# A change to a kernel

A Trainium2 kernel in raw Bass for eight cores. Each change is traced through the code before it is run; then its result is given, and at the end why.

## The inputs

The reference program's inputs, by name, type and shape, before any split over the cores:

~~~text
L0_attn_x: float32 [4, 1024, 128]
L0_attn_ln_w: float32 [128]
L0_attn_ln_b: float32 [128]
L0_attn_W_in: float32 [128, 512]
L0_attn_conv_w: float32 [256, 1, 4]
L0_attn_conv_b: float32 [256]
L0_attn_W_xproj: float32 [256, 136]
L0_attn_W_dt: float32 [8, 256]
L0_attn_b_dt: float32 [256]
L0_attn_A_log: float32 [256, 64]
L0_attn_D: float32 [256]
L0_attn_W_out: float32 [256, 128]
L0_ffn_wqkv: float32 [2, 128, 1536]
L0_ffn_q_scale: float32 [2, 64]
L0_ffn_k_scale: float32 [2, 64]
L0_ffn_wo: float32 [2, 512, 128]
L0_ffn_ln_g: float32 [2, 128]
L0_ffn_ln_b: float32 [2, 128]
L0_ffn_w1: float32 [2, 128, 682]
L0_ffn_b1: float32 [2, 682]
L0_ffn_w2: float32 [2, 341, 128]
L0_ffn_b2: float32 [2, 128]
L0_c: float32 [4, 128]
L0_wmod: float32 [128, 768]
~~~

## The kernel

This version passes the check below. Parts that the changes do not touch are left out, as marked.

~~~python
from contextlib import ExitStack
import numpy as np
import concourse.bass as bass
from concourse import mybir
F32 = mybir.dt.float32
BF16 = mybir.dt.bfloat16
ALU = mybir.AluOpType
ACT = mybir.ActivationFunctionType
AX = mybir.AxisListType.X
P = 128
BATCHES = 4
CORES = 8
PARTS = CORES // BATCHES
L = 1024
BANK = 512
NC2 = L // BANK
D = 128
HALVES = 2
DI = HALVES * P
NS = 64
TAPS = 4
RANK = D // 16
GRP = 32
NG = 2 * NS // GRP
LAYERS = 2
HEADS = 8
DH = 64
WIN = 64
PAIRS = HEADS // 2
INNER = HEADS * DH
HID = int(D * 4 * 2 / 3)
FB = 3
FROWS = [min(P, HID - P * f) for f in range(FB)]
OWN = 9 * WIN
REACH = LAYERS * (WIN + 2)
HALO = 4
LIVE = OWN + HALO
WARM = L - LIVE
OFF = L - OWN
LW = LIVE // NC2
KEPT = L - OWN
assert OWN - REACH + HALO >= KEPT and LIVE % NC2 == 0
AW = OWN + WIN
CW = AW // NC2
A0 = L - AW
NWIN = OWN // WIN
CWIN = CW // WIN
ATILES = AW // P
BLOCKS = 2 * PAIRS
SQUARES = 2 * PAIRS
STEPS = NC2 * BLOCKS
CCOLS = [(WIN - HALO, CW), (CW, AW)]
FCOLS = [(WIN, CW), (CW, AW)]
TILES = BANK // P
T_BLOCKS = 4
T_PAIRS = T_BLOCKS // 2
TURNED = T_BLOCKS * P
UPRIGHT = LIVE - TURNED
T0 = L - TURNED
ROWS_B = 4
C_PIECES = 8
C_PIECE = NS // C_PIECES
EARLY = (BANK - HALVES * UPRIGHT) // HALVES
STATES = 3
WARM_UPS = 12
TURNS = 4
DA_BANK = 4
HT_BANK = 3
SPANS = [(0, slice(0, BANK)), (0, slice(BANK, L)), (1, slice(0, L))]
UP_BANK = 2
EPS = 1e-5
GELU = "gelu_and_others"
EXP = "exp_and_others"
LOG = "natural_log"
SILU = "silu_and_others"
LOG_EXP = "natural_log_exp_and_others"
LN2 = float(np.log(2.0))
NORM_SHIFT = 20
LN_SLACK = 2e-7
class Steps:
    def __init__(self, eng, sem):
        self.eng, self.sem, self.k = eng, sem, 0
    def done(self, inst):
        inst.then_inc(self.sem, 1)
        self.k += 1
        return self.k
    def wait(self, k=None):
        self.eng.wait_ge(self.sem, self.k if k is None else k)
FFN_IN_ATTN = {7: [("wo", 0, 0)], 8: [("dev", 0, 0)], 9: [("var", 0, 0)], 11: [("norm", 0, 0)]}
FFN_BETWEEN = [[("ag", 0, 0), ("wo", 1, 0), ("ag", 0, 1), ("ag", 0, 2), ("dev", 1, 0), ("w2", 0, 0), ("var", 1, 0)],
               [("ag", 0, 0), ("wo", 1, 0), ("ag", 0, 1), ("dev", 1, 0), ("ag", 0, 2), ("var", 1, 0), ("w2", 0, 0)]]
FFN_IN_PROJ = {0: [("norm", 1, 0)], 1: [("ag", 1, 0)], 3: [("ag", 1, 1)], 4: [("ag", 1, 2)], 6: [("w2", 1, 0)]}
VALUES_AT = {8: (0, 1), 9: (2,), 10: (3,), 11: (4,)}
ACT_NORM_AT = 8
DVE_NORM_AT = {9: (0, 1), 10: (2, 3)}
QUERY_NORMS_AT = 12
INV_AT = {12: (0, 1), 13: (2, 3)}
SCALED_AT = {13: (0, 1), 14: (2, 3)}
LATE_INV_AT = {1: range(0, 4)}
PREPARE_AT = range(11, 17)
WO_BANKS = (5, 4)
W2_BANKS = (3, 5)
def row_banks(ch, f, last):
    return (0, 1) if f == 1 and (ch == 0 or last) else (6, 7)
VECS = {"ln_w": 1, "ln_b": 1, "c": 1, "flag": 1, "conv_b": HALVES, "b_dt": HALVES, "D": HALVES, "qk": 4 * LAYERS,
        "ln_g": LAYERS, "ln_b2": LAYERS, "b2": LAYERS, "b1": 2 * FB * LAYERS}
def adaln_block(nc, x, vecs, W_in, conv_w, W_xproj, W_dt, A_log, W_out, wqkv, wo, w1, w2, wmod,
                k_ident, k_centre, k_heads, k_spread, k_mask, k_tables, out):
    b_rows = nc.dram_tensor("b_rows", (NS, L), F32, kind="Internal").ap()
    c_rows = nc.dram_tensor("c_rows", (NS, UPRIGHT), F32, kind="Internal").ap()
    with ExitStack() as ctx:
        def sb(name, shape, dt=F32):
            return ctx.enter_context(nc.sbuf_tensor(name, shape, dt))
        def sem(name):
            return ctx.enter_context(nc.semaphore(name))
        ps = ctx.enter_context(nc.psum_tensor("ps", [P, 8, BANK], F32))
        def banks(first, n=NC2, rows=slice(0, P)):
            return ps[rows, first:first + n, :].rearrange("p a b -> p (a b)")
        ident = sb("ident", [P, P])
        ident16 = sb("ident16", [P, P], BF16)
        centre = sb("centre", [P, P])
        mean_col = sb("mean_col", [P, 1])
# ... lines 123 to 144 left out
        unhead = sb("unhead", [P, P])
        mask = sb("mask", [P, 2, BANK], BF16)
        ARENA = 35700
        arena = sb("arena", [P, ARENA])
        used = [0]
        def carve(n):
            a = arena[:, used[0]:used[0] + n]
            used[0] += n
            assert used[0] <= ARENA, used[0]
            return a
        def carve3(a, n):
            return carve(a * n).rearrange("p (a n) -> p a n", a=a)
# ... lines 157 to 165 left out
        A = carve3(HALVES, NS)
# ... lines 167 to 191 left out
        LN_WIDTHS = (BANK, BANK, CW)
        N_SCALED = 6
        def decay(m):
            return banks(DA_BANK + NC2 * m)
        def blocks_of(width):
            return [min(c, width - P) for c in range(0, width, P)]
        def pair_of(k):
            return slice(2 * k, 2 * k + 2)
        def layer_weights(take):
            return {"qkv": take(3 * INNER), "rot": take(2 * INNER), "o": take(PAIRS * D), "1": take(2 * HID),
                    "2": take(FB * D), "tables": take(4 * AW)}
# ... lines 203 to 205 left out
        def take_first(n):
            taken[0] += n
            return first_weights[:, taken[0] - n:taken[0]]
# ... lines 209 to 232 left out
        fdev, fsq = lnB[:, 0:CW], lnB[:, BANK:BANK + CW]
        names = """consts_in centre_in x0_in x1_in vecs_in warm_up mod_in mamba_in attn_in silu_c mod_ps mod_sb consts_ok prep_ok a_ok
            ln_dev ln_sq ln_var_ps ln_eps ln_rstd ln_bc ln_kept hres_ok gate_ok xn_ok xi_ps conv_ok xc_ps z_ps u_ok zs_ok
            wxt_ps wxt_ok wstep_ps wstep_ok bc_ps bc_ok b_out c_out dt_ps sp_abs sp_y sp_t sp_relu sp_ok du_ok up_free up_acc
            ct_ps ct_ok dbu_ok dbp_ok tail_ok da_ok h_ok hc_ok y_acc ht_ps ht_ok yt_acc y_up gated gated_t back_ps gated_up
            mix_ps x1_ok batch_ok
            ident16_ok qbd_ok w0_in w1_in w0_ok w1_ok hs_ok v_ps v_ok v_moved qk_ps sq_ok ss_ps halves_ok raw_ok
            norm_log norm_exp norm_min inv_ps qcol_ps q_ok k_ok
            sim_ps max_ok exp_ok sum_ok rsum_ok prob_ok pt_ps pt_ok o_ps o_ok wo_ps attn_ok fs_ok
# ... lines 242 to 256 left out
        def layer_loads(l):
            full = (FB - 1) * P
            return [(w_qkv[l], wqkv[l]), (tables[l], k_tables),
                    (w_o[l], wo[l].rearrange("(a p) n -> p a n", p=P)), (w_1[l], w1[l]),
                    (w_2[l][:, 0:FB - 1, :], w2[l, 0:full].rearrange("(a p) n -> p a n", p=P)),
                    (w_2[l][0:FROWS[-1], FB - 1, :], w2[l, full:HID])]
        N_LOADS = len(layer_loads(0))
        weights_in, weights_ok = [s["w0_in"], s["w1_in"]], [s["w0_ok"], s["w1_ok"]]
        def head_halves(w):
            return w[:, 0:2 * INNER].rearrange("p (h a d) -> p h a d", a=2, d=DH // 2)
        def table(act, name):
            act.sem_inc(s["marks"], 1)
            act.preload_act_table_set(name)
# ... lines 270 to 278 left out
            for dst, src in layer_loads(0):
                sp.dma_start(dst, src).then_inc(weights_in[0], 16)
            sp.dma_start(heads[:], k_heads).then_inc(s["consts_in"], 16)
            def b_load(G):
                sp.dma_start(B_row[G % ROWS_B], b_rows[G:G + 1].broadcast_to([P, L])).then_inc(b_in[G % ROWS_B], 16)
            sp.wait_ge(s["bc_ok"], NC2)
            sp.dma_start(b_rows, bc[0:NS]).then_inc(s["b_out"], 16)
            sp.dma_start(c_rows, bc[NS:2 * NS, WARM:T0]).then_inc(s["c_out"], 16)
            sp.wait_ge(s["b_out"], 16)
            def c_load(k):
                states = slice(k * C_PIECE, (k + 1) * C_PIECE)
                sp.dma_start(C_up[:, states, :], c_rows[states].unsqueeze(0).broadcast_to([P, C_PIECE, UPRIGHT]))\
                    .then_inc(c_in[k], 16)
            for G in range(2):
                b_load(G)
            sp.wait_ge(s["c_out"], 16)
            c_load(0)
            for G in range(2, ROWS_B):
                b_load(G)
            for G in range(ROWS_B, NS):
                sp.wait_ge(s["dbu_ok"], G - ROWS_B + 1)
                sp.wait_ge(s["dbp_ok"], HALVES * (G - ROWS_B + 1))
                b_load(G)
                if G % C_PIECE == ROWS_B and G // C_PIECE + 1 < C_PIECES:
                    c_load(G // C_PIECE + 1)
            sp.wait_ge(s["batch_ok"], NC2)
            for dst, src in layer_loads(1):
                sp.dma_start(dst, src).then_inc(weights_in[1], 16)
            for l in range(LAYERS):
                sp.wait_ge(s["v_ok"], ATILES * (l + 1) + 2)
                sp.dma_start(vtok[0:WIN, 1:NWIN:2, :], vtok[WIN:P, 0:NWIN - 1:2, :]).then_inc(s["v_moved"], 16)
                sp.dma_start(vtok[WIN:P, 1:NWIN:2, :], vtok[0:WIN, 2:NWIN:2, :]).then_inc(s["v_moved"], 16)
            for ch, (c0, c1) in enumerate(FCOLS):
                sp.wait_ge(s["end_ok"], ch + 1)
                sp.dma_start(out[:, c0 - WIN:c1 - WIN], xT[:, A0 + c0:A0 + c1]).then_inc(s["stored"], 16)
            sp.wait_ge(s["stored"], 16 * NC2)
        @block.tensor
        def _(pe):
            def variances(bank, squares, t0, width):
                for t, c in enumerate(blocks_of(width)):
                    mm = pe.matmul(ps[:, bank, t:t + 1], squares[:, t0 + c:t0 + c + P], mean_col[:], start=True, stop=True)
                return mm
            def on_all_rows(bank, ch, width):
                for t in range(len(blocks_of(width))):
                    n = min(P, width - t * P)
                    mm = pe.matmul(ps[:, bank, t * P:t * P + n], rstd[:, ch, t:t + 1].broadcast_to([P, P]),
                                   ident[:, P - n:], start=True, stop=True)
                return mm
            def deviations(src, waits):
                for ch in range(NC2):
                    pe.wait_ge(*waits[ch])
                    x_ch = src(ch)
                    pe.matmul(ps[:, 4 + ch, 0:x_ch.shape[1]], centre[:], x_ch, start=True, stop=True)\
                        .then_inc(s["ln_dev"], 1)
            def ln_variances(q):
                for ch in range(NC2):
                    pe.wait_ge(s["ln_sq"], NC2 * q + ch + 1)
                    variances(6 + ch, lnB, ch * BANK, LN_WIDTHS[q]).then_inc(s["ln_var_ps"], 1)
            def ln_roots(q):
                for ch in range(NC2):
                    pe.wait_ge(s["ln_rstd"], NC2 * q + ch + 1)
                    on_all_rows(6 + ch, ch, LN_WIDTHS[q]).then_inc(s["ln_bc"], 1)
            def chunk(ap, ch, width=BANK, first=0):
                return ap[:, first + ch * width:first + (ch + 1) * width]
            for name in ("pt_ps", "o_ps"):
                pe.sem_inc(s[name], 2)
            pe.wait_ge(s["warm_up"], 1)
            for k in range(WARM_UPS):
                pe.matmul(ps[:, 7, :], warm_tile[:, 0:P], warm_tile, start=True, stop=True)
            pe.wait_ge(s["centre_in"], 16)
            deviations(lambda ch: chunk(xT, ch), [(x_in[ch], 16) for ch in range(NC2)])
            ln_variances(0)
            pe.wait_ge(s["silu_c"], 1)
            pe.wait_ge(s["mod_in"], 16 * len(mod_loads))
            for j in range(6):
                mm = pe.matmul(ps[:, 0, j:j + 1], wmod_s[:, j * D:(j + 1) * D], silu_c[:], start=True, stop=True)
            mm.then_inc(s["mod_ps"], 1)
            ln_roots(0)
            deviations(lambda ch: chunk(hres, ch), [(s["hres_ok"], ch + 1) for ch in range(NC2)])
            ln_variances(1)
            ln_roots(1)
            pe.wait_ge(s["mamba_in"], 16 * len(mamba_loads))
            for m in range(HALVES):
                mm = pe.transpose(ps[0:RANK, 0, m * P:(m + 1) * P], w_x[:, m, 0:RANK], ident[:])
            mm.then_inc(s["wxt_ps"], 1)
            def step_weights():
                pe.wait_ge(s["wxt_ok"], 1)
                for m in range(HALVES):
                    mm = pe.matmul(ps[:, 1, m * DI:(m + 1) * DI], w_xT[:, m * P:(m + 1) * P], w_dt[0:RANK, :],
                                   start=True, stop=True, skip_group_check=True)
                mm.then_inc(s["wstep_ps"], 1)
            pe.wait_ge(s["prep_ok"], 1)
            for ch in range(NC2):
                pe.wait_ge(s["xn_ok"], ch + 1)
                pe.matmul(ps[:, 2 + ch, :], w_in[:, P:DI], chunk(xn, ch, first=TAPS - 1), start=True, stop=True)\
                    .then_inc(s["xi_ps"], 1)
                if ch == 0:
                    step_weights()
            pe.wait_ge(s["wstep_ok"], 1)
            for ch in range(NC2):
                for k in range(TAPS):
                    mm = pe.matmul(ps[:, ch, :], w_taps[:, k, :], chunk(xn, ch, first=k),
                                   start=(k == 0), stop=(k == TAPS - 1))
                mm.then_inc(s["xc_ps"], 1)
            pe.wait_ge(s["conv_ok"], 1)
            def raw_steps(m, ch):
                for k in (1, 0):
                    mm = pe.matmul(ps[:, 2 - 2 * m + ch, :], w_step[:, k, m * P:(m + 1) * P], chunk(u[:, k, :], ch),
                                   start=(k == 1), stop=(k == 0), skip_group_check=True)
                return mm
            pe.wait_ge(s["u_ok"], 2)
            raw_steps(0, 0).then_inc(s["dt_ps"], 1)
            pe.wait_ge(s["u_ok"], 3)
            raw_steps(0, 1).then_inc(s["dt_ps"], 1)
            raw_steps(1, 0)
            raw_steps(1, 1).then_inc(s["dt_ps"], 1)
            def bc_rows(ch):
                for m in range(HALVES):
                    mm = pe.matmul(ps[:, 4 + ch, :], w_x[:, m, RANK:], chunk(u[:, m, :], ch),
                                   start=(m == 0), stop=(m == HALVES - 1))
                mm.then_inc(s["bc_ps"], 1)
            pe.wait_ge(s["ln_kept"], NC2 * 2)
            for ch in range(NC2):
                bc_rows(ch)
            pe.wait_ge(s["ln_bc"], NC2 * 2)
            pe.wait_ge(s["xn_ok"], NC2)
            for b in range(T_BLOCKS):
                block_of = slice(TAPS - 1 + T0 + b * P, TAPS - 1 + T0 + (b + 1) * P)
                mm = pe.matmul(ps[:, 6 + b // 2, b % 2 * DI:(b % 2 + 1) * DI], xn[:, block_of], w_in[:, DI:],
                               start=(b % 2 == 0), stop=True, skip_group_check=True)
            mm.then_inc(s["z_ps"], 1)
            pe.wait_ge(s["bc_ok"], NC2)
            for m in range(HALVES):
                mm = pe.matmul(ps[:, 4, m * UPRIGHT:(m + 1) * UPRIGHT], w_in[:, DI + m * P:DI + (m + 1) * P],
                               xn[:, TAPS - 1 + WARM:TAPS - 1 + T0], start=(m == 0), stop=True, skip_group_check=True)
            mm.then_inc(s["z_ps"], 1)
            for b in range(T_BLOCKS):
                for m in range(HALVES):
                    mm = pe.matmul(ps[:, 5, b * NS:(b + 1) * NS], u[:, m, T0 + b * P:T0 + (b + 1) * P],
                                   w_x[:, m, RANK + NS:], start=(b == 0 and m == 0), stop=(m == HALVES - 1),
                                   skip_group_check=True)
            mm.then_inc(s["ct_ps"], 1)
            pe.wait_ge(s["up_free"], 1)
            for m in range(HALVES):
                mm = pe.matmul(ps[:, UP_BANK, m * UPRIGHT:(m + 1) * UPRIGHT], diagD[:, m, :], u[:, m, WARM:T0],
                               start=(m == 0), stop=False, skip_group_check=True)
            mm.then_inc(s["up_acc"], 1)
            pe.wait_ge(s["up_free"], HALVES)
            for b in range(T_BLOCKS):
                for m in range(HALVES):
                    mm = pe.matmul(ps[:, b // 2, b % 2 * DI + m * P:b % 2 * DI + (m + 1) * P],
                                   u[:, m, T0 + b * P:T0 + (b + 1) * P], diagD[:, m, :],
                                   start=(b % 2 == 0 and m == 0), stop=False, skip_group_check=True)
            mm.then_inc(s["y_acc"], 1)
            def turn_pair(G, k):
                bank = ps[:, HT_BANK if G < NS - 1 or k == 0 else 6, :]
                pe.wait_ge(s["h_ok"], HALVES * (G + 1))
                if G or k:
                    if G < NS - 1 or k == 0:
                        pe.wait_ge(s["ht_ok"], T_PAIRS * G + k)
                for b in range(2):
                    for m in range(HALVES):
                        tokens = slice(UPRIGHT + (2 * k + b) * P, UPRIGHT + (2 * k + b + 1) * P)
                        mm = pe.transpose(bank[:, b * DI + m * P:b * DI + (m + 1) * P], hst[G % STATES][:, m, tokens],
                                          ident[:])
                mm.then_inc(s["ht_ps"], 1)
            def sum_pair(G, k):
                pe.wait_ge(s["ht_ok"], T_PAIRS * G + k + 1)
                pe.matmul(ps[:, k, :], ident[:], turned_C[(T_PAIRS * G + k) % TURNS], start=False, stop=False,
                          skip_group_check=True).then_inc(s["yt_acc"], 1)
            def sum_upright(G):
                pe.wait_ge(s["hc_ok"], G + 1)
                pe.wait_ge(s["dbu_ok"], min(G + 5, NS))
                pe.matmul(ps[:, UP_BANK, 0:HALVES * UPRIGHT], ident[:], up_C[G % 2].rearrange("p a n -> p (a n)"),
                          start=False, stop=False, skip_group_check=True).then_inc(s["y_up"], 1)
            for G in range(NS):
                turn_pair(G, 0)
                if G:
                    sum_pair(G - 1, 1)
                    sum_upright(G - 1)
                turn_pair(G, 1)
                sum_pair(G, 0)
            sum_pair(NS - 1, 1)
            sum_upright(NS - 1)
            pe.wait_ge(s["h_ok"], HALVES * NS)
            for k in range(T_PAIRS):
                pe.wait_ge(s["gated_t"], k + 1)
                for b in range(2):
                    for m in range(HALVES):
                        mm = pe.transpose(ps[:, 7 - 4 * k, m * DI + b * P:m * DI + (b + 1) * P],
                                          gated_t[:, 2 * k + b, m * P:(m + 1) * P], ident[:])
                mm.then_inc(s["back_ps"], 1)
            for ch in range(NC2):
                pe.wait_ge(s["gated"], ch + 1)
                if ch == 0:
                    pe.wait_ge(s["gated_up"], 1)
                for m in range(HALVES):
                    mm = pe.matmul(ps[:, 4 + ch, 0:LW], w_out[:, m, :], chunk(zs[:, m, :], ch, LW),
                                   start=(m == 0), stop=(m == HALVES - 1))
                mm.then_inc(s["mix_ps"], 1)
            deviations(lambda ch: chunk(xT, ch, CW, A0), [(s["x1_ok"], ch + 1) for ch in range(NC2)])
            ln_variances(2)
            ln_roots(2)
            def project(l, st):
                ch, j = st // BLOCKS, st % BLOCKS
                c0, c1 = CCOLS[ch]
                col = (j // PAIRS) * INNER + (j % PAIRS) * P
                if j == 0:
                    pe.wait_ge(s["hs_ok"], NC2 * l + ch + 1)
                if j == 1 and l:
                    pe.wait_ge(s["f_out"], NC2 * (l - 1) + ch + 2)
                pe.wait_ge(s["halves_ok"], STEPS * l + st + 1)
                bank = 2 * (st % 2)
                pe.matmul(ps[:, bank, 0:c1 - c0], w_qkv[l][:, col:col + P], hs[:, c0:c1], start=True, stop=True)
                pe.matmul(ps[:, bank + 1, 0:c1 - c0], w_rot[l][:, col:col + P], hs[:, c0:c1],
                          start=True, stop=True).then_inc(s["qk_ps"], 1)
            def values(l, t):
                n = ATILES * l + t
                pe.wait_ge(s["v_ok"], n + 1)
                pe.matmul(ps[:, 6 + n % 2, :], hs[:, t * P:(t + 1) * P], w_qkv[l][:, 2 * INNER:],
                          start=True, stop=True).then_inc(s["v_ps"], 1)
            def norms(l, st):
                ch, kind = st // BLOCKS, st % BLOCKS // PAIRS
                first = st - st % PAIRS
                pe.wait_ge(s["sq_ok"], STEPS * l + first + PAIRS + 2)
                width = CCOLS[ch][1] - CCOLS[ch][0]
                for hp in range(PAIRS):
                    mm = pe.matmul(ps[hp * GRP:(hp + 1) * GRP, 4 + ch, 0:width], heads[:, kind, :],
                                   qsq[:, (first + hp) % SQUARES, 0:width], start=(kind == 0), stop=(kind == 1),
                                   skip_group_check=True)
                mm.then_inc(s["ss_ps"], 1)
            def query_norms(l, ch):
                pe.wait_ge(s["norm_min"], NC2 * l + ch + 1)
                c0 = CCOLS[ch][0]
                for w in range(max(ch * CWIN, 1), (ch + 1) * CWIN):
                    cols = slice(w * WIN - c0, (w + 1) * WIN - c0)
                    for h in range(2):
                        mm = pe.matmul(ps[h * DH:(h + 1) * DH, 4 + ch, w % CWIN * PAIRS:(w % CWIN + 1) * PAIRS],
                                       ninv[:, cols], ident[:, h:P:GRP],
                                       start=True, stop=True)
                mm.then_inc(s["qcol_ps"], 1)
            def inverse(l, f):
                ch, hp = f // PAIRS, f % PAIRS
                pe.wait_ge(s["norm_min"], NC2 * l + ch + 1)
                rows = slice(hp * GRP, (hp + 1) * GRP)
                if f > 1:
                    pe.wait_ge(s["k_ok"], NC2 * PAIRS * l + f)
                else:
                    pe.wait_ge(s["v_ok"], ATILES * (l + 1) + 2)
                width = CCOLS[ch][1] - CCOLS[ch][0]
                pe.matmul(ps[:, 6 + f % 2, 0:width], unhead[rows, :], ninv[rows, 0:width],
                          start=True, stop=True).then_inc(s["inv_ps"], 1)
            def scores(l, w):
                n = NWIN * l + w
                pe.wait_ge(s["exp_ok"], n + 1)
                if w < 2:
                    pe.wait_ge(s["halves_ok"], STEPS * l + STEPS - 2 + n % 2 + 3)
                if (w + 1) % CWIN in (0, 1):
                    pe.wait_ge(s["k_ok"], PAIRS * (NC2 * l + (w + 1) // CWIN + 1) + 1)
                pe.matmul(ps[:, n % 2, :], ident16[:], mask[:, min(w, 1), :], start=True, stop=False,
                          skip_group_check=True)
                for hp in range(PAIRS):
                    mm = pe.matmul(ps[:, n % 2, hp * P:(hp + 1) * P], qbd[:, hp, w + 1, :],
                                   kT[:, hp, w * WIN:(w + 2) * WIN], start=False, stop=True, skip_group_check=True)
                mm.then_inc(s["sim_ps"], 1)
            def turn(l, w):
                n = NWIN * l + w
                pe.wait_ge(s["prob_ok"], n + 3)
                pe.wait_ge(s["pt_ok"], n + 1)
                for hp in range(PAIRS):
                    mm = pe.transpose(ps[:, 2 + n % 2, hp * P:(hp + 1) * P], pr[:, n % 2, hp * P:(hp + 1) * P], ident[:])
                mm.then_inc(s["pt_ps"], 1)
            def weigh(l, w):
                n = NWIN * l + w
                pe.wait_ge(s["pt_ok"], n + 3)
                if w % 2:
                    pe.wait_ge(s["v_moved"], 32 * (l + 1))
                pe.wait_ge(s["o_ok"], n + 1)
                for hp in range(PAIRS):
                    for h in range(2):
                        head = slice(hp * P + h * DH, hp * P + (h + 1) * DH)
                        mm = pe.matmul(ps[h * DH:(h + 1) * DH, 4, hp * WIN:(hp + 1) * WIN], vtok[:, w, head],
                                       pT[:, n % 2, head], start=True, stop=True, skip_group_check=True)
                mm.then_inc(s["o_ps"], 1)
            def ffn(l, what, ch, f):
                K = NC2 * l + ch
                c0, c1 = FCOLS[ch]
                width = c1 - c0
                if what == "wo":
                    pe.wait_ge(s["o_ok"], NWIN * l + c1 // WIN)
                    if K and ch == 0:
                        pe.wait_ge(s["f_in"], K)
                    for hp in range(PAIRS):
                        mm = pe.matmul(ps[:, WO_BANKS[ch], 0:width], w_o[l][:, hp, :], oT[:, hp, c0 - WIN:c1 - WIN],
                                       start=(hp == 0), stop=(hp == PAIRS - 1))
                    mm.then_inc(s["wo_ps"], 1)
                if what == "dev":
                    pe.wait_ge(s["fs_ok"], K + 1)
                    if ch:
                        pe.wait_ge(s["f_in"], K)
                    else:
                        pe.wait_ge(s["attn_ok"], K + 1)
                    pe.matmul(ps[:, 5, 0:width], centre[:], fs[:, c0:c1], start=True, stop=True).then_inc(s["f_dev"], 1)
                if what == "var":
                    pe.wait_ge(s["f_sq"], K + 1)
                    pe.wait_ge(s["f_kept"], K + 1)
                    variances(5, fsq, 0, width).then_inc(s["f_var"], 1)
                if what == "norm":
                    pe.wait_ge(s["f_rstd"], K + 1)
                    on_all_rows(5, ch, width).then_inc(s["f_bc"], 1)
                if what == "ag":
                    rows, o = FROWS[f], f * P
                    a_bank, g_bank = row_banks(ch, f, l == LAYERS - 1)
                    pe.wait_ge(s["f_in"], K + 1)
                    if f == 0 and K:
                        if K <= NC2 * (LAYERS - 1):
                            pe.wait_ge(s["f_out"], K + 1)
                        else:
                            pe.wait_ge(s["end_ok"], K - NC2 * (LAYERS - 1))
                    apart = row_banks(ch, 1, l == LAYERS - 1) != row_banks(ch, 0, l == LAYERS - 1)
                    before = f - 1 if apart else f
                    if before > 0:
                        pe.wait_ge(s["ff_ok"], FB * K + before)
                    pe.matmul(ps[0:rows, a_bank, 0:width], w_1[l][:, o:o + rows], fin[:, c0:c1], start=True, stop=True)
                    pe.matmul(ps[0:rows, g_bank, 0:width], w_1[l][:, HID + o:HID + o + rows], fin[:, c0:c1],
                              start=True, stop=True).then_inc(s["ag_ps"], 1)
                if what == "w2":
                    for k, rows in enumerate(FROWS):
                        pe.wait_ge(s["ff_ok"], FB * K + k + 1)
                        mm = pe.matmul(ps[:, W2_BANKS[ch], 0:width], w_2[l][0:rows, k, :], abuf[0:rows, k, 0:width],
                                       start=(k == 0), stop=(k == FB - 1))
                    mm.then_inc(s["w2_ps"], 1)
            pe.wait_ge(s["attn_in"], 32)
            pe.wait_ge(s["consts_in"], 16)
            pe.wait_ge(s["ident16_ok"], 1)
            for l in range(LAYERS):
                pe.wait_ge(weights_in[l], 16 * N_LOADS)
                pe.wait_ge(weights_ok[l], N_SCALED)
                for st in range(STEPS + 1):
                    if st < STEPS:
                        project(l, st)
                    for f in INV_AT.get(st, ()):
                        inverse(l, f)
                    for t in VALUES_AT.get(st, ()):
                        values(l, t)
                    if st and st % PAIRS == 0:
                        norms(l, st - 1)
                    if st == QUERY_NORMS_AT:
                        query_norms(l, 0)
                    for piece in FFN_IN_PROJ.get(st, ()):
                        if l:
                            ffn(l - 1, *piece)
                scores(l, 0)
                for g in range(NWIN + 3):
                    if g + 1 < NWIN:
                        scores(l, g + 1)
                    if 2 <= g < NWIN + 2:
                        turn(l, g - 2)
                    for piece in FFN_IN_ATTN.get(g, ()):
                        ffn(l, *piece)
                    if g >= 3:
                        weigh(l, g - 3)
                    if g == min(LATE_INV_AT):
                        query_norms(l, 1)
                    for j in LATE_INV_AT.get(g, ()):
                        inverse(l, PAIRS + j)
                for piece in FFN_BETWEEN[l]:
                    ffn(l, *piece)
            for pieces in FFN_IN_PROJ.values():
                for piece in pieces:
                    ffn(LAYERS - 1, *piece)
        @block.scalar
        def _(act):
            own = Steps(act, s["act_step"])
            def ln_squares(q):
                width = LN_WIDTHS[q]
                for ch in range(NC2):
                    act.wait_ge(s["ln_dev"], NC2 * q + ch + 1)
                    act.activation(lnB[:, ch * BANK:ch * BANK + width], ps[:, 4 + ch, 0:width],
                                   ACT.Square).then_inc(s["ln_sq"], 1)
            def ln_eps(q):
                tiles = len(blocks_of(LN_WIDTHS[q]))
                for ch in range(NC2):
                    act.wait_ge(s["ln_var_ps"], NC2 * q + ch + 1)
                    act.activation(ln_var[:, ch, 0:tiles], ps[:, 6 + ch, 0:tiles], ACT.Identity, bias=epsv[:, 0:1]).then_inc(s["ln_eps"], 1)
            act.dma_start(centre[:], k_centre).then_inc(s["centre_in"], 16)
            act.dma_start(vec_s[:], vecs).then_inc(s["vecs_in"], 16)
            act.wait_ge(s["vecs_in"], 16)
            act.activation(silu_c[:], at["c"], ACT.Silu).then_inc(s["silu_c"], 1)
            act.wait_ge(s["consts_ok"], 1)
            for q in range(2):
                ln_squares(q)
                ln_eps(q)
            act.wait_ge(s["wxt_ps"], 1)
            act.copy(w_xT, ps[0:RANK, 0, 0:DI]).then_inc(s["wxt_ok"], 1)
            act.wait_ge(s["wstep_ps"], 1)
            act.copy(w_step.rearrange("p a n -> p (a n)"), ps[:, 1, 0:HALVES * DI]).then_inc(s["wstep_ok"], 1)
            for m, src, cols, ready in ((0, ps[:, 0, :], slice(0, BANK), (s["xc_ps"], 1)),
                                        (1, u[:, 1, :], slice(0, L), (s["conv_ok"], 1)),
                                        (0, ps[:, 1, :], slice(BANK, L), (s["xc_ps"], 2))):
                act.wait_ge(*ready)
                act.activation(u[:, m, cols], src, ACT.Silu, bias=at["conv_b"][:, m:m + 1]).then_inc(s["u_ok"], 1)
            table(act, EXP)
            for k, (m, cols) in enumerate(SPANS):
# ... lines 683 to 708 left out
            def decays(G, m):
                if G:
                    act.wait_ge(s["h_ok"], HALVES * (G - 1) + m + 1)
                act.activation(decay(m), steps[:, m, :], ACT.Exp, scale=A[:, m, G:G + 1]).then_inc(s["da_ok"], 1)
            def turned_outputs(G, k):
                n = T_PAIRS * G + k
                bank = ps[:, HT_BANK if G < NS - 1 or k == 0 else 6, :]
                act.wait_ge(s["ht_ps"], n + 1)
                if n >= TURNS:
                    act.wait_ge(s["yt_acc"], n - TURNS + 1)
                for b in range(2):
                    o = act.activation(turned_C[n % TURNS][:, b * DI:(b + 1) * DI], bank[:, b * DI:(b + 1) * DI], ACT.Copy,
                                       scale=C_cols[:, 2 * k + b, G:G + 1])
                o.then_inc(s["ht_ok"], 1)
# ... lines 723 to 744 left out
            def squares(l, st):
                n = STEPS * l + st
                act.wait_ge(s["qk_ps"], n + 1)
                if n >= SQUARES:
                    act.wait_ge(s["ss_ps"], (n - SQUARES) // PAIRS + 1)
                width = CCOLS[st // BLOCKS][1] - CCOLS[st // BLOCKS][0]
                act.activation(qsq[:, st % SQUARES, 0:width], ps[:, 2 * (st % 2), 0:width], ACT.Square).then_inc(s["sq_ok"], 1)
            def value_copy(l, t):
                n = ATILES * l + t
                act.wait_ge(s["v_ps"], n + 1)
                act.copy(vtok[:, 2 * t, :], ps[:, 6 + n % 2, :]).then_inc(s["v_ok"], 1)
            def norm_roots(l, ch):
                K, width = NC2 * l + ch, CCOLS[ch][1] - CCOLS[ch][0]
                act.wait_ge(s["ss_ps"], 2 * (K + 1))
                if K:
                    act.wait_ge(s["norm_min"], K)
                    act.wait_ge(s["qcol_ps"], K)
                    act.wait_ge(s["inv_ps"], PAIRS * K)
                act.activation(nlog[:, 0:width], ps[:, 4 + ch, 0:width], ACT.Ln, scale=float(2 ** NORM_SHIFT),
                               bias=epsv[:, 2:3]).then_inc(s["norm_log"], 1)
                act.wait_ge(s["norm_log"], K + 1)
                act.activation(ninv[:, 0:width], nlog[:, 0:width], ACT.Exp, scale=-0.5,
                               bias=epsv[:, 3:4]).then_inc(s["norm_exp"], 1)
            def exps(l, w):
                n = NWIN * l + w
                act.wait_ge(s["max_ok"], n + 1)
                act.wait_ge(s["prob_ok"], n + 1)
                for hp in range(PAIRS):
                    cols = slice(hp * P, (hp + 1) * P)
                    e = act.activation(ex[:, n % 2, cols], ps[:, n % 2, cols], ACT.Exp, bias=nmax[:, n % 2, hp:hp + 1],
                                       scale=qinv[:, w + 1, hp:hp + 1])
                e.then_inc(s["exp_ok"], 1)
            def turned(l, w):
                n = NWIN * l + w
                act.wait_ge(s["pt_ps"], n + 3)
                act.wait_ge(s["o_ps"], n + 1)
                act.copy(pT[:, n % 2, :], ps[:, 2 + n % 2, :]).then_inc(s["pt_ok"], 1)
            def ffn(l, what, ch, f):
                K = NC2 * l + ch
# ... lines 784 to 798 left out
            def prepare_weights(l, part):
                if part == 0:
                    act.wait_ge(weights_in[l], 16 * N_LOADS)
                if part < 2:
                    act.copy(head_halves(w_rot[l])[:, :, part, :], head_halves(w_qkv[l])[:, :, 1 - part, :])\
                        .then_inc(weights_ok[l], 1)
                else:
                    t = part - 2
                    act.activation(tables[l][:, t, :], tables[l][:, t, :], ACT.Copy, scale=qv[:, l, t:t + 1])\
                        .then_inc(weights_ok[l], 1)
# ... lines 809 to 842 left out
        def _(dve):
            own = Steps(dve, s["vec_step"])
            def ln_cols(q, ch):
                return slice(ch * BANK, ch * BANK + LN_WIDTHS[q])
            def ln_keep(q):
                width = LN_WIDTHS[q]
                for ch in range(NC2):
                    dve.wait_ge(s["ln_sq"], NC2 * q + ch + 1)
                    dve.tensor_copy(lnA[:, ln_cols(q, ch)], ps[:, 4 + ch, 0:width]).then_inc(s["ln_kept"], 1)
# ... lines 852 to 904 left out
            dve.sem_inc(s["prep_ok"], 1)
            dve.tensor_copy(ident16[:], ident[:]).then_inc(s["ident16_ok"], 1)
            ln_keep(1)
            ln_end(1, xn[:, TAPS - 1:], at["ln_w"], at["ln_b"], "xn_ok", off=OFF)
# ... lines 909 to 919 left out
            def series(k):
                m, cols = SPANS[k]
                y, t = spY[:, m, cols], spT[:, m, cols]
                dve.wait_ge(s["sp_t"], k + 1)
                own.done(dve.tensor_tensor(t, t, y, ALU.mult))
                own.wait()
                own.done(dve.scalar_tensor_tensor(t, t, -0.5, y, ALU.add, ALU.mult))
                own.wait()
                own.done(dve.scalar_tensor_tensor(t, t, 1.0, y, ALU.add, ALU.mult))
            def step_sizes(m):
                t = spT[:, m, :]
                dve.wait_ge(s["sp_ok"], m + 1)
                own.done(dve.scalar_tensor_tensor(t, spL[:, m, :], -LN_SLACK, t, ALU.add, ALU.max))
                own.wait()
                raw = banks(2 - 2 * m)
                dve.wait_ge(s["sp_relu"], m + 1)
                dve.tensor_tensor(delta_w[:, m, :], raw[:, 0:WARM], t[:, 0:WARM], ALU.add)
                own.done(dve.tensor_tensor(steps[:, m, WARM:], raw[:, WARM:], t[:, WARM:], ALU.add))
                own.wait()
                dve.sem_inc(s["up_free"], 1)
            def tails(m):
                last = WARM - 1
                dve.memset(steps[:, m, last:WARM], 0.0)
                dve.tensor_tensor_scan(steps[:, m, last - 1::-1], epsv[:, 1:2].broadcast_to([P, last]),
                                       delta_w[:, m, last:0:-1], 0.0, ALU.mult, ALU.add).then_inc(s["tail_ok"], 1)
            def step_inputs(m):
                for d, first, last in ((delta_w[:, m, :], 0, WARM), (steps[:, m, WARM:OFF], WARM, OFF)):
                    dve.scalar_tensor_tensor(du[:, m, first:last], d, at["flag"], u[:, m, first:last], ALU.mult, ALU.mult)
                dve.tensor_tensor(du[:, m, OFF:], steps[:, m, OFF:], u[:, m, OFF:], ALU.mult).then_inc(s["du_ok"], 1)
# ... lines 949 to 962 left out
            def early(G):
                dve.wait_ge(b_in[G % ROWS_B], 16 * (G // ROWS_B + 1))
                if G == 2:
                    dve.wait_ge(s["y_acc"], 1)
                if G > 4:
                    dve.wait_ge(s["y_up"], G - 4)
                row = B_row[G % ROWS_B][:, 0:EARLY].unsqueeze(1).broadcast_to([P, HALVES, EARLY])
                dve.tensor_tensor(dBu[G % 3][:, :, 0:EARLY], du_ps, row, ALU.mult).then_inc(s["dbu_ok"], 1)
            def reduce(G, m):
                dve.wait_ge(s["dbu_ok"], G + 1)
                dve.wait_ge(s["dbp_ok"], HALVES * G + m + 1)
                dve.wait_ge(s["da_ok"], HALVES * G + m + 1)
                warm = dBu[G % 3][:, m, 0:WARM]
                return own.done(dve.scalar_tensor_tensor(warm, decay(m)[:, 0:WARM], 1.0, warm, ALU.mult, ALU.mult,
                                                         accum_out=start[:, G % 2, m:m + 1]))
            def scan(G, m, summed):
                own.wait(summed)
                if G >= STATES:
                    dve.wait_ge(s["ht_ps"], T_PAIRS * (G - STATES + 1))
                    dve.wait_ge(s["hc_ok"], G - STATES + 1)
                dve.tensor_tensor_scan(hst[G % STATES][:, m, :], decay(m)[:, WARM:], dBu[G % 3][:, m, WARM:],
                                       start[:, G % 2, m:m + 1], ALU.mult, ALU.add).then_inc(s["h_ok"], 1)
# ... lines 985 to 1018 left out
            def shifted(ch, make, dst, inc):
                c0, c1 = ch
                make(dst[0:DH, c0:c1], slice(0, DH), c0, c1)
                last = min(c1, AW - 1)
                make(dst[DH:P, c0 + 1:last + 1], slice(DH, P), c0, last).then_inc(s[inc], 1)
# ... lines 1024 to 1029 left out
                def scaled_norm(out, rows, a, b):
                    at0 = ch * BANK - ch * CW
                    if a < WIN:
                        dve.tensor_scalar(out[:, 0:WIN - a], lnA[rows, at0 + a:at0 + WIN], early_mod[rows, 1:2],
                                          early_mod[rows, 0:1], ALU.mult, ALU.add)
                        out, a = out[:, WIN - a:], WIN
                    return dve.tensor_scalar(out, lnA[rows, at0 + a:at0 + b], mod[rows, 4:5], mod[rows, 3:4],
                                             ALU.mult, ALU.add)
                shifted((ch * CW, (ch + 1) * CW), scaled_norm, hs, "hs_ok")
                scaled_norm(hf[:, ch * CW:(ch + 1) * CW], slice(0, P), ch * CW, (ch + 1) * CW).then_inc(s["batch_ok"], 1)
            def second_heads(n):
                return n // BLOCKS * PAIRS + min(n % BLOCKS, PAIRS) if n > 0 else 0
# ... lines 1042 to 1069 left out
            def second_head(l, st):
                ch, j = st // BLOCKS, st % BLOCKS
                q0, (c0, c1) = FCOLS[ch][0], CCOLS[ch]
                rows, win = slice(DH, P), "p (w i) -> p w i"
                dve.wait_ge(s["qbd_ok"], 1)
                dve.wait_ge(s["halves_ok"], STEPS * l + st + 3)
                dve.tensor_tensor(qbd[rows, j, q0 // WIN:c1 // WIN, WIN:],
                                  qcos[rows, st % 2, q0 - c0:c1 - c0].rearrange(win, i=WIN),
                                  qsin[rows, st % 2, q0 - c0:c1 - c0].rearrange(win, i=WIN), ALU.add).then_inc(s["q_ok"], 1)
            def query_norms(l, ch):
                dve.wait_ge(s["qcol_ps"], NC2 * l + ch + 1)
                w0, w1 = max(ch * CWIN, 1), (ch + 1) * CWIN
                own.done(dve.tensor_copy(qinv[:, w0:w1, :], ps[:, 4 + ch, (w0 - ch * CWIN) * PAIRS:CWIN * PAIRS]
                                         .rearrange("p (w a) -> p w a", a=PAIRS)))
            def scaled(l, f):
                ch, hp = f // PAIRS, f % PAIRS
                c0, c1 = CCOLS[ch]
                dve.wait_ge(s["inv_ps"], NC2 * PAIRS * l + f + 1)
                dve.wait_ge(s["raw_ok"], STEPS * l + ch * BLOCKS + PAIRS + hp + 3)
                kk = kT[:, hp, c0:c1]
                dve.tensor_tensor(kk, kk, ps[:, 6 + f % 2, 0:c1 - c0], ALU.mult).then_inc(s["k_ok"], 1)
            def row_max(l, w):
                n = NWIN * l + w
                dve.wait_ge(s["sim_ps"], n + 1)
                m = nmax[:, n % 2, :]
                own.done(dve.tensor_reduce(m, ps[:, n % 2, :].rearrange("p (a j) -> p a j", j=P), AX, ALU.max,
                                           negate=True))
                own.wait()
                dve.tensor_tensor(m, m, qinv[:, w + 1, :], ALU.mult).then_inc(s["max_ok"], 1)
            def row_sum(l, w):
                n = NWIN * l + w
                dve.wait_ge(s["exp_ok"], n + 3)
                dve.tensor_reduce(ssum[:, n % 2, :], ex[:, n % 2, :].rearrange("p (a j) -> p a j", j=P),
                                  AX, ALU.add).then_inc(s["sum_ok"], 1)
            def row_rec(l, w):
                n = NWIN * l + w
                dve.wait_ge(s["sum_ok"], n + 1)
                dve.wait_ge(s["prob_ok"], n + 1)
                dve.reciprocal(srec[:, n % 2, :], ssum[:, n % 2, :]).then_inc(s["rsum_ok"], 1)
            def head_out(l, w):
                dve.wait_ge(s["o_ps"], NWIN * l + w + 3)
                dve.tensor_copy(oT[:, :, w * WIN:(w + 1) * WIN],
                                ps[:, 4, 0:PAIRS * WIN].rearrange("p (a i) -> p a i", i=WIN)).then_inc(s["o_ok"], 1)
            def ffn(l, what, ch, f):
                K = NC2 * l + ch
# ... lines 1115 to 1118 left out
                    def attended(out, rows, a, b):
                        return dve.tensor_tensor(out, hf[rows, a:b], ps[rows, WO_BANKS[ch], a - c0:b - c0], ALU.add)
# ... lines 1121 to 1157 left out
                        def layer_out(out, rows, a, b):
                            return dve.scalar_tensor_tensor(out, ps[rows, W2_BANKS[ch], a - c0:b - c0],
                                                            at["b2"][rows, l:l + 1], hf[rows, a:b], ALU.add, ALU.add)
# ... lines 1161 to 1210 left out
        def _(pool):
            def layer_norm(q):
                tiles = len(blocks_of(LN_WIDTHS[q]))
                for ch in range(NC2):
                    pool.wait_ge(s["ln_eps"], NC2 * q + ch + 1)
                    pool.tensor_tensor(rstd[:, ch, 0:tiles], ln_var[:, ch, 0:tiles],
                                       minus_half[:, 0:1].broadcast_to([P, tiles]), ALU.pow)\
                        .then_inc(s["ln_rstd"], 1)
            pool.memset(minus_half[:], -0.5).then_inc(s["pool_step"], 1)
            pool.wait_ge(s["pool_step"], 1)
            pool.wait_ge(s["mod_in"], 16 * len(mod_loads))
            pool.dma_start(unhead[:], k_spread).then_inc(s["attn_in"], 16)
            pool.dma_start(mask[:], k_mask).then_inc(s["attn_in"], 16)
            for q in range(2):
                layer_norm(q)
# ... lines 1226 to 1240 left out
            def inject(G):
                pool.wait_ge(b_in[G % ROWS_B], 16 * (G // ROWS_B + 1))
                for m in range(HALVES):
                    if G >= 3:
                        pool.wait_ge(s["h_ok"], HALVES * (G - 3) + m + 1)
                    pool.tensor_tensor(dBu[G % 3][:, m, EARLY:], du[:, m, EARLY:], B_row[G % ROWS_B][:, EARLY:], ALU.mult)\
                        .then_inc(s["dbp_ok"], 1)
            def upright_outputs(G):
                if G % C_PIECE == 0:
                    pool.wait_ge(c_in[G // C_PIECE], 16)
                pool.wait_ge(s["h_ok"], HALVES * (G + 1))
                if G >= 2:
                    pool.wait_ge(s["y_up"], G - 1)
                row = C_up[:, G, :].unsqueeze(1).broadcast_to([P, HALVES, UPRIGHT])
                pool.tensor_tensor(up_C[G % 2], hst[G % STATES][:, :, 0:UPRIGHT], row, ALU.mult).then_inc(s["hc_ok"], 1)
# ... lines 1256 to 1285 left out
            def probs(l, w):
                n = NWIN * l + w
                pool.wait_ge(s["rsum_ok"], n + 1)
                pool.wait_ge(s["pt_ps"], n + 1)
                pool.tensor_tensor(pr[:, n % 2, :].rearrange("p (a j) -> p a j", j=P),
                                   ex[:, n % 2, :].rearrange("p (a j) -> p a j", j=P),
                                   srec[:, n % 2, :].unsqueeze(2).broadcast_to([P, PAIRS, P]),
                                   ALU.mult).then_inc(s["prob_ok"], 1)
            def ffn(l, what, ch, f):
                K = NC2 * l + ch
                width = FCOLS[ch][1] - FCOLS[ch][0]
                if what == "var":
                    tiles = len(blocks_of(width))
                    pool.wait_ge(s["f_eps"], K + 1)
                    pool.tensor_tensor(rstd[:, ch, 0:tiles], ln_var[:, ch, 0:tiles],
                                       minus_half[:, 0:1].broadcast_to([P, tiles]), ALU.pow)\
                        .then_inc(s["f_rstd"], 1)
# ... lines 1303 to 1319 left out
def columns(v):
    return np.ascontiguousarray(v.reshape(-1, P).T)
def packed_vectors(a, batch, part):
    half = DH // 2
    qk = []
    for l in range(LAYERS):
        for name in ("L0_ffn_q_scale", "L0_ffn_k_scale"):
            v = a[name][l]
            qk += [np.tile(v, 2), np.tile(np.concatenate([v[half:], v[:half]]), 2)]
# ... lines 1329 to 1337 left out
def constants(part):
# ... lines 1339 to 1350 left out
    usual, first = np.concatenate([prev, own], 1), np.concatenate([np.full_like(own, no), own], 1)
    mask = np.stack([np.concatenate([usual if part else first] * PAIRS, 1), np.concatenate([usual] * PAIRS, 1)], 1)
    mask = np.concatenate([mask, mask], 0).astype(np.float32)
    half = np.arange(0, DH, 2, dtype=np.float32)
    freq = np.float32(1.0) / np.float32(10000.0) ** (half / np.float32(DH))
# ... lines 1356 to 1364 left out
    tables = np.concatenate([tables, tables], 0).astype(np.float32)
    return {"k_ident": ident, "k_centre": centre, "k_heads": heads, "k_spread": spread, "k_mask": mask,
            "k_tables": tables}
def kernel(**inputs):
# ... lines 1369 to 1385 left out
    args = [nc.dram_tensor(n, v.shape, mybir.dt.from_np(v.dtype), kind="ExternalInput").ap()
            for n, v in maps[0].items()]
    y = nc.dram_tensor("out_y", (D, OWN), F32, kind="ExternalOutput").ap()
# ... lines 1389 to 1400 left out
~~~

## The check

Each version is built for the chip and then run in the instruction-level simulator with its race detector on. The run must end, and the outputs must be finite and agree with the reference within bounds. A version can fail by a data race, a semaphore race, a deadlock, NaN or inf, wrong values, a read of memory that it has not written, or a refusal by the build. The simulator fills memory that was never written with NaN and refuses most reads of bytes that still belong to an earlier tile. The race detector takes semaphore waits and drains, with what follows from them, as order. Queue order serves between TensorE's matmuls and transposes, except in the row-tile case below; on another engine it does not order a compute instruction's write after an earlier compute instruction's read, whatever the distance. It also counts as data races, when nothing orders them, two engines on one PSUM bank and 32-partition quadrant, reads included; two matmuls from different row tiles of one tiling mode into one bank and quadrant; and two Pool instructions in which different Q7 cores both read or both write the same 16 partitions, the cores being counted from each operand's start partition. A wait on an engine's compute instruction covers its earlier compute instructions. Most reads of SBUF or PSUM bytes last written under another tensor's name are refused, padding included.

## Change 1, to the kernel above

~~~diff
--- before.py
+++ after.py
@@ -476,9 +476,18 @@
                     mm = pe.matmul(ps[:, 4 + ch, 0:LW], w_out[:, m, :], chunk(zs[:, m, :], ch, LW),
                                    start=(m == 0), stop=(m == HALVES - 1))
                 mm.then_inc(s["mix_ps"], 1)
+            def keep_awake(n):
+                for k in range(n):
+                    pe.matmul(ps[:, 3, :], ident16[:], mask[:, 0, :], start=True, stop=True, skip_group_check=True)
+            pe.wait_ge(s["attn_in"], 16)
+            pe.wait_ge(s["ident16_ok"], 1)
+            keep_awake(2)
             deviations(lambda ch: chunk(xT, ch, CW, A0), [(s["x1_ok"], ch + 1) for ch in range(NC2)])
+            keep_awake(1)
             ln_variances(2)
+            keep_awake(4)
             ln_roots(2)
+            keep_awake(5)
             def project(l, st):
                 ch, j = st // BLOCKS, st % BLOCKS
                 c0, c1 = CCOLS[ch]
~~~

### Trace

1. The diff, in order.
- A new `keep_awake(n)` issues n matmuls into `ps[:, 3, :]`, stationary `ident16[:]`, moving `mask[:, 0, :]`, with no increment.
- Two new waits: `pe.wait_ge(s["attn_in"], 16)` and `pe.wait_ge(s["ident16_ok"], 1)`.
- `keep_awake(2)` stands before the third `deviations`, `keep_awake(1)` after it, `keep_awake(4)` after `ln_variances(2)`, and `keep_awake(5)` after `ln_roots(2)`, before `project`.

2. Operand legality. `ident16` is [128, 128] bf16 and `mask[:, 0, :]` is [128, 512] bf16. The output is [128, 512] fp32, which is 2048 bytes: exactly one bank, on all four quadrants. K is 128, so no row tiles arise. These operands are legal.

3. Is anyone still reading bank 3 when the first `keep_awake(2)` writes it? Earlier users of bank 3 are `turn_pair` (`HT_BANK = 3`) and the back transposes `ps[:, 7 - 4 * k, ...]`, where k=0 gives bank 7 and k=1 gives bank 3. The readers of the turned states in `turned_outputs` end with `ht_ok`, and `sum_pair(NS - 1, 1)` waits `T_PAIRS * 63 + 1 + 1 = 128`, the last copy. The reader of the k=1 back transposes is in lines left out. TensorE has waited `gated` at 2 before `keep_awake`, and chunk 1 of `zs` (columns 290 to 579) needs the tokens turned in bank 3. The printed lines suggest closure here, but the increment is not shown, so no fault is claimed.

4. Later users of bank 3. For l=0, `project` at st=0 takes banks 0 and 1; st=1 takes banks 2 and 3 with `start=True`. These are TensorE writes after TensorE writes in one full-array tile, and queue order serves. The `qk_ps` readers of bank 3 begin only after st=1. `start=True` clears written-bits in bank 3 only. `deviations` uses banks 4 and 5, while `ln_variances` and `ln_roots` use 6 and 7. No collision follows from these.

5. Is `ident16` written in time? The copy is `dve.tensor_copy(ident16[:], ident[:]).then_inc(s["ident16_ok"], 1)`, and the new wait of 1 covers its single printed increment. It is issued before `ln_keep(1)`, long before this point, and does not depend on the new matmuls. This closes.

6. Does `attn_in >= 16` mean that `mask` has landed? The increments are, on Pool:
`pool.dma_start(unhead[:], k_spread).then_inc(s["attn_in"], 16)`
`pool.dma_start(mask[:], k_mask).then_inc(s["attn_in"], 16)`
No wait stands between them, so both are in flight on one semaphore and its full value is 32. The original consumer waits `pe.wait_ge(s["attn_in"], 32)`, which comes after all the new matmuls.

7. Running it: if `unhead` finishes first, the count is 16 with `mask` still in flight, and the wait passes. If `mask` finishes first, the count is also 16. Ten engine completions of one and six of the other also give 16. The Trainium skill's DMA page states that each engine posts its own +1, that two DMAs in flight sharing a semaphore let a threshold pass on the other's early completions, and that only one semaphore per in-flight transfer is safe. Nothing orders the two by queue. So the value 16 is met by different increments, which is a semaphore race at the wait itself.

8. Could other lines already order the mask DMA before this wait? Earlier TensorE waits are on `gated`, `x1_ok`-side work, `h_ok` and so on. Pool issues both DMAs early and goes on to `layer_norm`, but issuing is not completion, and here a Pool compute instruction's increment says nothing of the landing of a DMA that Pool has not waited for. No printed line before `keep_awake` waits `attn_in` at 32. In practice the loads land long before, so the numbers would be right, yet the order is not established.

9. The same gap leaves the reads of `mask[:, 0, :]` unordered with the DMA's write, a data race as a second consequence. It is met one instruction later than the wait. Values of the dummy product are never consumed, since st=1 overwrites bank 3, so wrong values or NaN in outputs do not follow.

10. Deadlock: both semaphores reach their thresholds without help from the new matmuls, so no cycle arises.

11. Weighing: bank 3 use looks sound, and `ident16` is covered. The threshold 16 on a semaphore with two concurrent increments of 16 is a fault on every schedule for an order-based detector, and it is met at the wait, before the unordered read of `mask`. The forecast is a semaphore race, with a data race on `mask` as the nearest alternative.

Verdict before the run: it fails with a semaphore race (chance of passing: 5 in 100).

### Result

The version failed with a semaphore race.

~~~text
SemaphoreRace: PE (I-1657) waits for semaphore $108 attn_in >= 16, which can be met by Pool (I-5666) (incremented it to 16) and also by Pool (I-5667) (incremented it to 32): on hardware the wait may pass after either.
~~~

## Trying a fix

Steps 6 and 7 of the trace found this fault. PE (I-1657) is the new `pe.wait_ge(s["attn_in"], 16)`; Pool (I-5666) and Pool (I-5667) are the `unhead` and `mask` loads, which raise `attn_in` to 16 and 32. A repair must wait for both: 32, as the later printed wait does.

~~~diff
--- before.py
+++ after.py
@@ -480,5 +480,5 @@
                 for k in range(n):
                     pe.matmul(ps[:, 3, :], ident16[:], mask[:, 0, :], start=True, stop=True, skip_group_check=True)
-            pe.wait_ge(s["attn_in"], 16)
+            pe.wait_ge(s["attn_in"], 32)
             pe.wait_ge(s["ident16_ok"], 1)
             keep_awake(2)
~~~

At 32 both loads must have landed, so the wait is met in one way and the reads of `mask` are ordered after its load. Pool issues both loads early, so no deadlock arises. The remaining risk is bank 3: the reader of the k=1 back transposes stands in lines left out, and if `gated` at 2 does not cover it, the first `keep_awake(2)` would collide with it. That cover seems likely, since `gated` feeds the last chunk of `zs`. Chance of passing: 80 in 100.

The patched version passed the check.

The run confirms that a wait for both loads removes the race, and no second fault showed; the patched version was not run on a chip. The patch cures the fault and keeps every `keep_awake` call. The dummy matmuls now also wait for `unhead`, which they do not read. "A repair must wait for both" was too strong: a semaphore of its own for the `mask` load would also make the wait exact. The forecast's doubt about bank 3 rested on left-out lines, as it said, and the check found no collision there.

## Why change 1 failed

The rule comes from the message: a wait must not be satisfiable by either of two increments that nothing orders. For DMA loads that can be in flight at the wait, as here, the increment that a wait does not count is safe only if it is ordered after the wait or after the increments that the wait counts, and neither holds for these two loads. Before the change, `pe.wait_ge(s["attn_in"], 32)` protected these loads. On a chip the early pass is possible by the Trainium skill's DMA page, but the printed code discards the products: bank 3's later matmul groups open with `start=True`, its transposes overwrite, and real uses of `mask` follow the wait for 32.

The trace in hindsight. The forecast was right, and by the right cause; steps 6 and 7 decided it.

Step 3, "Earlier users of bank 3 are": the list leaves out the `xi_ps` matmul of chunk 1 (`ps[:, 2 + ch, :]`) and `raw_steps(0, 1)`, which also write bank 3, well before the turned states.

Step 7, "only one semaphore per in-flight transfer is safe", is too strong: the patched version keeps both loads on `attn_in` and waits for their total, 32.

Step 8, "Earlier TensorE waits are on `gated`, `x1_ok`-side work": the first `x1_ok` wait is inside the `deviations` call that follows `keep_awake(2)`.

Step 9, "one instruction later than the wait": the `ident16_ok` wait stands between, so the first `mask` read is the second instruction after it.

Step 9, "st=1 overwrites bank 3": it writes c1 - c0 = 320 - 60 = 260 of 512 columns.

Step 8's "the loads land long before" is a guess, not run. Step 3 rested on left-out readers of bank 3; the patched version settles that doubt for the simulator. Step 9's unordered `mask` read is absent from the patched version.

To carry over. When a change adds an earlier wait on a semaphore that several DMAs increment, list every increment that can be in flight and check that each one the threshold does not count is ordered after the wait or after the increments that it counts. If neither holds, wait for the total or give the load its own semaphore.
